# A change to a kernel

A Trainium2 kernel in raw Bass. Each change is traced through the code before it is run; then its result is given, and at the end why.

## The inputs

The reference program's inputs, by name, type and shape:

~~~text
x: float32 [8, 256, 128]
ctx_1024: float32 [8, 256, 128]
mask_BxS2_bf1: bool [8, 256]
L0_xattn_w_q: float32 [128, 128]
L0_xattn_w_k: float32 [128, 128]
L0_xattn_w_v: float32 [128, 128]
L0_xattn_w_o: float32 [128, 128]
L0_ffn_w_gate: int32 [384, 128]
L0_ffn_w_up: int32 [384, 128]
L0_ffn_w_down: int32 [128, 384]
~~~

## The kernel

This version passes the check below. Parts that the changes do not touch are left out, as marked.

~~~python
from contextlib import ExitStack
import concourse.bass as bass
from concourse import mybir
F32 = mybir.dt.float32
BF16 = mybir.dt.bfloat16
I32 = mybir.dt.int32
U8 = mybir.dt.uint8
ALU = mybir.AluOpType
ACT = mybir.ActivationFunctionType
AX = mybir.AxisListType
P = 128
HEADS = 16
DK = 8
PARTS = 3
PRODUCTS = 6
Q_GROUPS = ((2, 1, 3), (1, 4, 2), (0, 1, 1))
K_GROUPS = ((0, 1, 3), (3, 2, 2), (4, 1, 1))
SPREAD = DK * PRODUCTS
MASK_ROW = SPREAD
SHIFT_ROW = MASK_ROW + 1
MAX_ROWS = MASK_ROW + 1
ROWS = SHIFT_ROW + 2
HALF_ROWS = 64
RING = 16
LANES = 4
QUADS = HEADS // LANES
VCOLS = 32
V_RING = 4
WEIGHT_SCALE = 1.0 / 127.0
EPS = 1e-5
ONES_PAIR = 1.0 + 0x3F80 / 2.0**23
def build(nc, x, ctxT, mask, wkq_in, wvo_in, wff_in, out):
    _, B, TT, D = x.shape
    S = TT * P
    HALF = HEADS // 2
    CH = 3
    LAST = B - 1
    SCALE = float(DK) ** -0.5
    with ExitStack() as ctx:
        def sb(name, shape, dt):
            return ctx.enter_context(nc.sbuf_tensor(name, shape, dt))
        def bank(name):
            return ctx.enter_context(nc.psum_tensor(name, [P, 512], F32))
        def sem(name):
            return ctx.enter_context(nc.semaphore(name))
        score_bank = [bank(f"score_bank{i}") for i in range(2)]
        max_bank = [bank(f"max_bank{i}") for i in range(2)]
        pv_bank, post_bank, ffn_bank, prep_bank = (bank(f"{n}_bank") for n in ("pv", "post", "ffn", "prep"))
        k_rows = [nc.dram_tensor(f"k_rows{b}", [SPREAD, HEADS * S], BF16, kind="Internal") for b in range(B)]
        q_rows = [nc.dram_tensor(f"q_rows{b}", [SPREAD, HEADS * S], BF16, kind="Internal") for b in range(B)]
# ... lines 51 to 56 left out
        wff = sb("wff", [P, CH * 3, P], F32)
# ... lines 58 to 62 left out
        x1 = sb("x1", [P, B, TT, D], F32)
# ... lines 64 to 76 left out
        stats2 = sb("stats2", [P, TT, 6], F32)
        moments2 = sb("moments2", [P, TT, 2], F32)
        var2 = sb("var2", [P, TT], F32)
        rstd2 = sb("rstd2", [P, TT], F32)
        xn2 = sb("xn2", [P, TT, D], F32)
        xn2_t = sb("xn2_t", [P, S], F32)
        neg_max = sb("neg_max", [P, 2, TT, HEADS], F32)
        max_parts = sb("max_parts", [P, 2, TT, 2, HALF], BF16)
        max_t = [sb(f"max_t{g}", [2 * HALF, S], BF16) for g in range(2)]
        probs = sb("probs", [P, RING, TT, S], F32)
        pv_t = sb("pv_t", [P, 2, S], F32)
        recip = sb("recip", [P, 4 * LANES, 2], F32)
        attn = sb("attn", [P, TT, 2, LANES, 2, DK], F32)
        attn_t = sb("attn_t", [P, S], F32)
        tanh = sb("tanh", [P, 2, S], F32)
        gated = sb("gated", [P, 2, S], F32)
        hidden = sb("hidden", [P, CH, S], F32)
        x_in = [sem(f"x_in{i}") for i in range(3)]
        ctx_in = [sem(f"ctx_in{i}") for i in range(4)]
        wkq_loaded, wvo_loaded, wff_loaded, mask_loaded = (sem(f"{w}_loaded") for w in ("wkq", "wvo", "wff", "mask"))
        k_bounced = [sem(f"k_bounced{b}") for b in range(B)]
        q_bounced = [sem(f"q_bounced{b}") for b in range(B)]
        k_spread = [sem(f"k_spread{b}") for b in range(B)]
        q_spread = [sem(f"q_spread{b}") for b in range(B)]
        k_half, q_half = ([sem(f"{n}_half{g}") for g in range(2)] for n in "kq")
        shift_spread = [[sem(f"shift_spread{b}_{g}") for g in range(2)] for b in range(B)]
        stored = sem("stored")
        ident_zero, ident_ready, consts_ready = sem("ident_zero"), sem("ident_ready"), sem("consts_ready")
        q_filled, k_filled = [sem(f"q_filled{i}") for i in range(2)], [sem(f"k_filled{i}") for i in range(2)]
        v_zero, v_filled = sem("v_zero"), sem("v_filled")
        mask_sub, mask_ready = sem("mask_sub"), sem("mask_ready")
        table_loaded, wff_ready = sem("table_loaded"), sem("wff_ready")
        k_proj, q_proj, kq_proj, v_proj = sem("k_proj"), sem("q_proj"), sem("kq_proj"), sem("v_proj")
        xn1_turned, xn2_turned = sem("xn1_turned"), sem("xn2_turned")
        scores_ready, max_scores_ready = sem("scores_ready"), sem("max_scores_ready")
        max_turned, pv_done, pv_turned = sem("max_turned"), sem("pv_done"), sem("pv_turned")
        attn_turned, attn_proj = sem("attn_turned"), sem("attn_proj")
        gate_up, down_done = sem("gate_up"), sem("down_done")
        probs_ready, pv_copied = sem("probs_ready"), sem("pv_copied")
# ... lines 116 to 124 left out
        gated_done, hidden_done, y_done = sem("gated_done"), sem("hidden_done"), sem("y_done")
        rstd1_done, xn1_done, rstd2_done, xn2_done = (sem(n) for n in ("rstd1_done", "xn1_done", "rstd2_done",
                                                                       "xn2_done"))
# ... lines 128 to 132 left out
        def rows(ops, b, n):
            first = HALF_ROWS * (b % 2)
            return ops[(b // 2) % 2][first:first + n]
        def x_wait(eng, b):
            eng.wait_ge(x_in[min(b, 2)], 16)
        def ctx_wait(eng, b):
            eng.wait_ge(ctx_in[(0, 1, 2, 2, 3, 3, 3, 3)[b]], 16)
        def from_dram(eng, b, side):
            dram, ops, wrote, landed = ((q_rows, q_ops, q_bounced, q_spread), (k_rows, k_ops, k_bounced, k_spread))[side]
            eng.wait_ge(wrote[b], 16 * PARTS)
            if b >= 4:
                eng.wait_ge(scores_ready, HEADS * (b - 3))
            eng.dma_start(rows(ops, b, SPREAD).rearrange("r h s -> r (h s)"), dram[b].ap()).then_inc(landed[b], 16)
        def half_from_dram(eng, side, g):
            dram, ops, landed = ((q_rows, q_ops, q_half), (k_rows, k_ops, k_half))[side]
            eng.dma_start(rows(ops, 0, SPREAD)[:, HALF * g:HALF * (g + 1)].rearrange("r h s -> r (h s)"),
                          dram[0].ap()[:, HALF * S * g:HALF * S * (g + 1)]).then_inc(landed[g], 16)
        def spread_mask(eng, b):
            first = HALF_ROWS * (b % 2) + MASK_ROW
            eng.dma_start(k_ops[(b // 2) % 2][first:first + 1],
                          mask_bias[b:b + 1, :].rearrange("o (n s) -> o n s", n=1).broadcast_to([1, HEADS, S]))\
                .then_inc(k_spread[b], 16)
        @block.sync
        def _(sp):
            def to_dram(b, side, part):
                dram, groups, landed = ((q_rows, Q_GROUPS, q_bounced), (k_rows, K_GROUPS, k_bounced))[side]
                first, stride, n = groups[part]
                of = kq_parts[:, b % 2, part, S * (1 - side):S * (2 - side)]
                to = dram[b].ap()
                row = HEADS * S
                sp.dma_start(bass.AP(to.tensor, first * DK * row, [(S, P), (stride * DK * row, n), (1, S)]),
                             bass.AP(of.tensor, of.offset, [of.ap[0], (0, n), of.ap[1]])).then_inc(landed[b], 16)
            def spread_shift(b, g):
                first = HALF_ROWS * (b % 2) + SHIFT_ROW
                sp.wait_ge(max_t_ready, 2 * b + g + 1)
                sp.dma_start(q_ops[(b // 2) % 2][first:first + 2, HALF * g:HALF * (g + 1)], max_t[g][:, :])\
                    .then_inc(shift_spread[b][g], 16)
            def store(b):
                sp.wait_ge(y_done, b + 1)
                sp.dma_start(out[:, b], y[:, b]).then_inc(stored, 16)
            sp.dma_start(ctx_all[:, 0], ctxT[:, 0]).then_inc(ctx_in[0], 16)
            sp.dma_start(x_all[:, 0], x[:, 0]).then_inc(x_in[0], 16)
# ... lines 175 to 204 left out
                    for side in (1, 0):
                        for part, done in enumerate((part1_done, part2_done, part3_done)):
                            sp.wait_ge(done, b + 1)
                            to_dram(b + 2, side, part)
                if b >= 3:
                    store(b - 3)
                if b + 2 < B:
                    if b == 0:
                        sp.wait_ge(k_filled[1], 1)
                        sp.wait_ge(q_filled[1], 1)
                    from_dram(sp, b + 2, 1)
                    spread_mask(sp, b + 2)
                    from_dram(sp, b + 2, 0)
                if b + 1 < B:
                    spread_shift(b + 1, 0)
            for b in range(B - 3, B):
                store(b)
            sp.wait_ge(stored, 16 * B)
        @block.tensor
        def _(pe):
            def scores(b, k, t):
                n = HEADS * b + k
                if t == 0:
                    if k % HALF == 0:
                        pe.wait_ge(shift_spread[b][k // HALF], 16)
                    if n >= 2:
                        pe.wait_ge(probs_ready, n - 1)
                mm = pe.matmul(score_bank[k % 2][:, t * S:(t + 1) * S], rows(k_ops, b, ROWS)[:, k, t * P:(t + 1) * P],
                               rows(q_ops, b, ROWS)[:, k, :], start=True, stop=True)
                if t == TT - 1:
                    mm.then_inc(scores_ready, 1)
            def max_scores(b, k, t):
                n = HEADS * b + k
                if t == 0:
                    if b == 0 and k % HALF == 0:
                        pe.wait_ge(k_spread[0], 16)
                        pe.wait_ge(k_half[k // HALF], 16)
# ... lines 242 to 250 left out
                if t == TT - 1:
                    mm.then_inc(max_scores_ready, 1)
            def turn_xn1(b, to):
                pe.wait_ge(xn1_done, b + 1)
                for t in range(TT):
                    mm = pe.transpose(to[:, t * P:(t + 1) * P], xn1[:, t], ident[:, :])
                mm.then_inc(xn1_turned, 1)
            def project_k(b, to):
                ctx_wait(pe, b)
                return pe.matmul(to, wkq[:, 0], ctx_all[:, b], start=True, stop=True)
            def project_q(b, to):
                pe.wait_ge(xn1_t_ready, b + 1)
                return pe.matmul(to, wkq[:, 1], xn1_t[:, :], start=True, stop=True)
            def project_v(b, to):
                for t in range(TT):
                    mm = pe.matmul(to[:, t * P:(t + 1) * P], ctx_all[:, b, t * P:(t + 1) * P], wvo[:, 0],
                                   start=True, stop=True)
                mm.then_inc(v_proj, 1)
            def turn_max(b, g, to):
                pe.wait_ge(max_part2, 2 * b + g + 1)
                turned = to[:, :].bitcast(BF16)
                for t in range(TT):
                    mm = pe.transpose(turned[0:2 * HALF, t * P:(t + 1) * P],
                                      max_parts[:, g, t].rearrange("p i h -> p (i h)"), ident_bf[:, :])
                mm.then_inc(max_turned, 1)
            def times_v(b, quad):
                pe.wait_ge(probs_ready, HEADS * b + LANES * (quad + 1))
                if quad == 0:
                    pe.wait_ge(v_ready, b + 1)
                    if b:
                        pe.wait_ge(pv_copied, b)
                g, s = quad // 2, quad % 2
                for t in range(TT):
                    for lane in range(LANES):
                        mm = pe.matmul(pv_bank[VCOLS * lane:VCOLS * (lane + 1), g * S:(g + 1) * S],
                                       v_ops[b % V_RING][:, t, LANES * g + lane, s],
                                       probs[:, (LANES * quad + lane) % RING, t],
                                       start=quad == 0 and t == 0, stop=quad == QUADS - 1 and t == TT - 1,
                                       skip_group_check=True)
                mm.then_inc(pv_done, 1)
            def turn_pv(b):
                pe.wait_ge(pv_copied, b + 1)
                if b == 0:
                    pe.wait_ge(max_t_ready, 1)
                else:
                    pe.wait_ge(xn2_t_ready, b)
                for t in range(TT):
                    for g in range(2):
                        n = 2 * t + g
                        mm = pe.transpose(post_bank[:, n * P:(n + 1) * P], pv_t[:, g, t * P:(t + 1) * P], ident[:, :])
                mm.then_inc(pv_turned, 1)
            def turn_attn(b):
                pe.wait_ge(attn_done, b + 1)
                for t in range(TT):
                    mm = pe.transpose(post_bank[:, t * P:(t + 1) * P],
                                      attn[:, t].rearrange("p g l s d -> p (g l s d)"), ident[:, :])
                mm.then_inc(attn_turned, 1)
            def project_attn(b):
                pe.wait_ge(attn_t_ready, b + 1)
                for t in range(TT):
                    mm = pe.matmul(post_bank[:, t * P:(t + 1) * P], attn_t[:, t * P:(t + 1) * P], wvo[:, 1],
                                   start=True, stop=True)
                mm.then_inc(attn_proj, 1)
            def turn_xn2(b):
                pe.wait_ge(xn2_done, b + 1)
                for t in range(TT):
                    mm = pe.transpose(post_bank[:, t * P:(t + 1) * P], xn2[:, t], ident[:, :])
                mm.then_inc(xn2_turned, 1)
            def project_gate(b, c, to):
                pe.wait_ge(xn2_t_ready, b + 1)
                pe.matmul(to[:, 0:S], wff[:, 2 * c], xn2_t[:, :], start=True, stop=True)
            def project_up(b, c, to):
                pe.matmul(to[:, S:2 * S], wff[:, 2 * c + 1], xn2_t[:, :], start=True, stop=True).then_inc(gate_up, 1)
            def project_gate_up(b, c, to):
                project_gate(b, c, to)
                project_up(b, c, to)
            def project_down(b, t, to):
                pe.wait_ge(hidden_done, CH * (b + 1))
                for c in range(CH):
                    mm = pe.matmul(to[:, t * P:(t + 1) * P], hidden[:, c, t * P:(t + 1) * P], wff[:, 2 * CH + c],
                                   start=c == 0, stop=c == CH - 1)
                if t == TT - 1:
                    mm.then_inc(down_done, 1)
            def both(b, k):
                for n in (k, k + 1):
                    for t in range(TT):
                        scores(b, n, t)
                        if b < LAST:
                            max_scores(b + 1, n, t)
            def keep_warm(n, to):
                for _ in range(n):
                    pe.matmul(to[:, 0:P], ident_bf[:, :], ident_bf[:, :], start=True, stop=True)
            def max_head(b, k):
                for t in range(TT):
                    max_scores(b, k, t)
            pe.wait_ge(ident_ready, 2)
            keep_warm(18, pv_bank)
            pe.wait_ge(wkq_loaded, 16)
            project_k(0, score_bank[0][:, 0:S]).then_inc(k_proj, 1)
            project_k(1, max_bank[0][:, 0:S]).then_inc(k_proj, 1)
            keep_warm(16, pv_bank)
            turn_xn1(0, score_bank[1])
            keep_warm(6, pv_bank)
            project_q(0, ffn_bank[:, 0:S]).then_inc(q_proj, 1)
            pe.wait_ge(wvo_loaded, 16)
            project_v(0, post_bank)
# ... lines 357 to 363 left out
            for k in range(HEADS):
# ... lines 365 to 371 left out
                if k == 12:
                    pe.wait_ge(xn1_t_ready, 3)
                    project_k(2, prep_bank[:, 0:S])
                    project_q(2, prep_bank[:, S:2 * S]).then_inc(kq_proj, 1)
            pe.wait_ge(q_rest, 2)
            for b in range(LAST):
# ... lines 378 to 406 left out
                if b >= 2:
                    if b >= 3:
                        pe.wait_ge(y_done, b - 2)
                    else:
                        pe.wait_ge(wff_ready, 1)
                    project_gate_up(b - 2, 0, ffn_bank)
                both(b, 6)
                if prep:
                    pe.wait_ge(xn1_t_ready, b + 4)
                    project_k(b + 3, prep_bank[:, 0:S])
                    project_q(b + 3, prep_bank[:, S:2 * S]).then_inc(kq_proj, 1)
                if b >= 1:
                    turn_attn(b - 1)
# ... lines 420 to 429 left out
                if b >= 2:
                    pe.wait_ge(hidden_done, CH * (b - 2) + 1)
                    project_gate_up(b - 2, 1, ffn_bank)
                both(b, 12)
                times_v(b, 1)
                if prep:
                    pe.wait_ge(max_t_ready, 2 * b + 3)
                    project_v(b + 3, prep_bank)
                both(b, 14)
                if b >= 2:
                    pe.wait_ge(hidden_done, CH * (b - 2) + 2)
                    project_gate_up(b - 2, 2, ffn_bank)
                times_v(b, 2)
            b = LAST
            both(b, 0)
            turn_xn2(b - 2)
            pe.wait_ge(max_t_ready, 2 * b + 1)
            turn_max(b, 1, prep_bank)
            times_v(b - 1, 3)
            both(b, 2)
            project_down(b - 3, 0, ffn_bank)
            project_down(b - 3, 1, ffn_bank)
            both(b, 4)
            turn_pv(b - 1)
            pe.wait_ge(max_done, HEADS * B)
            project_gate_up(b - 2, 0, max_bank[0])
            both(b, 6)
            project_gate_up(b - 2, 1, max_bank[1])
            turn_attn(b - 1)
            both(b, 8)
            times_v(b, 0)
            pe.wait_ge(y_done, b - 2)
            project_gate_up(b - 2, 2, ffn_bank)
            project_attn(b - 1)
            both(b, 10)
            times_v(b, 1)
            both(b, 12)
            project_down(b - 2, 0, max_bank[0])
            project_down(b - 2, 1, max_bank[0])
            turn_xn2(b - 1)
            both(b, 14)
            times_v(b, 2)
            project_gate_up(b - 1, 0, max_bank[1])
            times_v(b, 3)
            project_gate_up(b - 1, 1, ffn_bank)
            pe.wait_ge(max_t_ready, 2 * B)
            project_gate_up(b - 1, 2, prep_bank)
            turn_pv(b)
            turn_attn(b)
            pe.wait_ge(y_done, b - 1)
            project_down(b - 1, 0, max_bank[0])
            project_down(b - 1, 1, max_bank[0])
            project_attn(b)
            keep_warm(44, pv_bank)
            turn_xn2(b)
            keep_warm(6, pv_bank)
            pe.wait_ge(probs_ready, HEADS * B)
            project_gate_up(b, 0, score_bank[0])
            project_gate_up(b, 1, score_bank[1])
            project_gate_up(b, 2, max_bank[1])
            keep_warm(12, pv_bank)
            project_down(b, 0, ffn_bank)
            project_down(b, 1, ffn_bank)
        @block.scalar
        def _(act):
            def exp(b, k):
                n = HEADS * b + k
                if k % LANES == 0 and n >= RING:
                    act.wait_ge(pv_done, n // LANES - RING // LANES + 1)
                act.wait_ge(scores_ready, n + 1)
                act.activation(probs[:, k % RING].rearrange("p t s -> p (t s)"), score_bank[k % 2][:, :], ACT.Exp,
                               scale=SCALE).then_inc(probs_ready, 1)
            def copy_max_t(b, g, of):
                act.wait_ge(max_turned, 2 * b + g + 1)
                if b:
                    act.wait_ge(shift_spread[b - 1][g], 16)
                act.activation(max_t[g][:, :], of[:, :].bitcast(BF16)[0:2 * HALF, 0:S], ACT.Copy)\
                    .then_inc(max_t_ready, 1)
            def copy_pv(b):
                act.wait_ge(pv_done, QUADS * (b + 1))
                if b:
                    act.wait_ge(pv_turned, b)
                act.activation(pv_t[:, :, :].rearrange("p g s -> p (g s)"), pv_bank[:, :], ACT.Copy)\
                    .then_inc(pv_copied, 1)
            def copy_attn_t(b):
                act.wait_ge(attn_turned, b + 1)
                if b:
                    act.wait_ge(attn_proj, b)
                act.activation(attn_t[:, :], post_bank[:, 0:S], ACT.Copy).then_inc(attn_t_ready, 1)
            def copy_xn1_t(b, of):
                act.wait_ge(xn1_turned, b + 1)
                if b:
                    if b <= 2:
                        act.wait_ge(q_proj, b)
                    else:
                        act.wait_ge(kq_proj, b - 2)
                act.activation(xn1_t[:, :], of[:, 0:S], ACT.Copy).then_inc(xn1_t_ready, 1)
            def copy_xn2_t(b):
                act.wait_ge(xn2_turned, b + 1)
                if b:
                    act.wait_ge(gate_up, CH * b)
                act.activation(xn2_t[:, :], post_bank[:, 0:S], ACT.Copy).then_inc(xn2_t_ready, 1)
            def copy_kq(b):
                act.wait_ge(kq_proj, b - 1)
                if b > 2:
                    act.wait_ge(rest_done, b - 2)
                act.activation(kq_f[:, :], prep_bank[:, :], ACT.Copy).then_inc(kq_copied, 1)
            def part1(b, part, proj, of, lo, done):
                act.wait_ge(proj, b + 1)
                act.activation(kq_parts[:, b, part, lo:lo + S], of, ACT.Copy).then_inc(done, 1)
            def place_v(b, of):
                act.wait_ge(v_proj, b + 1)
                if b < V_RING:
                    act.wait_ge(v_filled, b + 1)
                else:
                    act.wait_ge(pv_done, QUADS * (b - V_RING + 1))
                to = v_ops[b % V_RING][:, :, :, :, :]
                act.activation(bass.AP(to.tensor, to.offset, [to.ap[0], (2 * VCOLS, TT * HEADS // 2), (VCOLS + DK, 2),
                                                              (1, DK)]),
                               of[:, 0:TT * D].rearrange("p (n s d) -> p n s d", s=2, d=DK), ACT.Copy)\
                    .then_inc(v_ready, 1)
            def gate_tanh(b, c, of):
                n = CH * b + c
                act.wait_ge(gate_up, n + 1)
                if n >= 2:
                    act.wait_ge(gated_done, n - 1)
                act.activation(tanh[:, n % 2], of[:, 0:S], ACT.Tanh, scale=0.5 * WEIGHT_SCALE).then_inc(tanh_ready, 1)
            act.dma_start(wkq[:, :, :], wkq_in).then_inc(wkq_loaded, 16)
            act.dma_start(wvo[:, :, :], wvo_in).then_inc(wvo_loaded, 16)
# ... lines 559 to 585 left out
            act.wait_ge(wff_loaded, 16)
            act.activation(wff[:, :, :], wff_int[:, :, :], ACT.Copy).then_inc(wff_ready, 1)
            for b in range(LAST):
                exp(b, 0)
# ... lines 590 to 609 left out
                if b >= 1:
                    copy_attn_t(b - 1)
                exp(b, 8)
                exp(b, 9)
                copy_max_t(b + 1, 0, prep_bank)
                exp(b, 10)
                exp(b, 11)
                if b >= 2:
                    gate_tanh(b - 2, 1, ffn_bank)
                exp(b, 12)
                exp(b, 13)
                if b + 3 < B:
                    place_v(b + 3, prep_bank)
                exp(b, 14)
                exp(b, 15)
                if b >= 2:
                    gate_tanh(b - 2, 2, ffn_bank)
            b = LAST
            exp(b, 0)
            exp(b, 1)
            copy_xn2_t(b - 2)
            copy_max_t(b, 1, prep_bank)
            exp(b, 2)
            exp(b, 3)
            copy_pv(b - 1)
            exp(b, 4)
            exp(b, 5)
            gate_tanh(b - 2, 0, max_bank[0])
            exp(b, 6)
            exp(b, 7)
            copy_attn_t(b - 1)
            gate_tanh(b - 2, 1, max_bank[1])
            exp(b, 8)
            exp(b, 9)
            gate_tanh(b - 2, 2, ffn_bank)
            for k in range(10, 14):
                exp(b, k)
            copy_xn2_t(b - 1)
            exp(b, 14)
            exp(b, 15)
            gate_tanh(b - 1, 0, max_bank[1])
            copy_pv(b)
            gate_tanh(b - 1, 1, ffn_bank)
            gate_tanh(b - 1, 2, prep_bank)
            copy_attn_t(b)
            copy_xn2_t(b)
            gate_tanh(b, 0, score_bank[0])
            gate_tanh(b, 1, score_bank[1])
            gate_tanh(b, 2, max_bank[1])
        @block.vector
        def _(dve):
            def head_max(b, k):
                dve.wait_ge(max_scores_ready, HEADS * b + k + 1)
                dve.tensor_reduce(neg_max[:, b % 2, :, k], max_bank[k % 2][:, :].rearrange("p (t s) -> p t s", t=TT),
                                  AX.X, ALU.max, negate=True).then_inc(max_done, 1)
            def parts_of_max(b, g):
                of = neg_max[:, b % 2, :, HALF * g:HALF * (g + 1)]
                dve.wait_ge(max_done, HEADS * b + HALF * (g + 1))
                dve.tensor_copy(max_parts[:, g, :, 0], of).then_inc(max_part1, 1)
                dve.wait_ge(max_part1, 2 * b + g + 1)
                dve.tensor_tensor(max_parts[:, g, :, 1], of, max_parts[:, g, :, 0], ALU.subtract)\
                    .then_inc(max_part2, 1)
            def stats_of_x(b):
                x_wait(dve, b)
                for t in range(TT):
                    ins = dve.bn_stats(stats1[:, b, t], x_all[:, b, t])
                ins.then_inc(stats1_done, 1)
            def moments_of_x(b):
                dve.wait_ge(stats1_done, b + 1)
                for t in range(TT):
                    ins = dve.bn_aggr(moments1[:, b, t], stats1[:, b, t])
                ins.then_inc(moments1_done, 1)
            def eps_of_x(b):
                dve.wait_ge(moments1_done, b + 1)
                dve.tensor_scalar(var1[:, TT * b:TT * (b + 1)], moments1[:, b, :, 1], EPS, None, ALU.add)\
                    .then_inc(var1_done, 1)
            def normalise_x(b):
                dve.wait_ge(rstd1_done, b + 1)
                if b:
                    dve.wait_ge(xn1_turned, b)
                for t in range(TT):
                    n = TT * b + t
                    ins = dve.tensor_scalar(xn1[:, t], x_all[:, b, t], moments1[:, b, t, 0:1], rstd1[:, n:n + 1],
                                            ALU.subtract, ALU.mult)
                ins.then_inc(xn1_done, 1)
            def rest(b, part1, of, to, lo, done):
                dve.wait_ge(part1, b + 1)
                dve.tensor_tensor(to[:, lo:lo + S], of, kq_parts[:, b, 0, lo:lo + S], ALU.subtract).then_inc(done, 1)
            def part3(part2, lo, done):
                dve.wait_ge(part2, 1)
                dve.tensor_tensor(kq_parts[:, 0, 2, lo:lo + S], kq_rest[:, lo:lo + S], kq_parts[:, 0, 1, lo:lo + S],
                                  ALU.subtract).then_inc(done, 1)
            def reciprocals(b):
                dve.wait_ge(pv_turned, b + 1)
                turned = post_bank[:, :].rearrange("p (n c) -> p n c", c=VCOLS)
                dve.reciprocal(recip[:, :, :], turned[:, :, 2 * DK:2 * DK + 2]).then_inc(recip_done, 1)
            def normalise(b):
                dve.wait_ge(recip_done, b + 1)
                turned = post_bank[:, :].rearrange("p (n c) -> p n c", c=VCOLS)
                n = 2 * TT * LANES
                dve.tensor_tensor(attn[:, :, :, :, :, :].rearrange("p t g l s d -> p (t g l) s d"),
                                  turned[:, :, 0:2 * DK].rearrange("p n (s d) -> p n s d", s=2),
                                  recip[:, :, :].rearrange("p n (s o) -> p n s o", o=1).broadcast_to([P, n, 2, DK]),
                                  ALU.mult).then_inc(attn_done, 1)
            def residual(b):
                dve.wait_ge(attn_proj, b + 1)
                dve.tensor_tensor(x1[:, b], post_bank[:, 0:TT * D].rearrange("p (t d) -> p t d", t=TT), x_all[:, b],
                                  ALU.add).then_inc(x1_done, 1)
            def stats_of_x1(b):
                dve.wait_ge(x1_done, b + 1)
                for t in range(TT):
                    ins = dve.bn_stats(stats2[:, t], x1[:, b, t])
                ins.then_inc(stats2_done, 1)
            def moments_of_x1(b):
                dve.wait_ge(stats2_done, b + 1)
                if b:
                    dve.wait_ge(xn2_done, b)
                for t in range(TT):
                    ins = dve.bn_aggr(moments2[:, t], stats2[:, t])
                ins.then_inc(moments2_done, 1)
            def eps_of_x1(b):
                dve.wait_ge(moments2_done, b + 1)
                dve.tensor_scalar(var2[:, :], moments2[:, :, 1], EPS, None, ALU.add).then_inc(var2_done, 1)
            def hide(b, c, of):
                n = CH * b + c
                dve.wait_ge(tanh_ready, n + 1)
                dve.scalar_tensor_tensor(out=gated[:, n % 2], in0=tanh[:, n % 2], scalar=1.0, in1=of[:, 0:S],
                                         op0=ALU.add, op1=ALU.mult).then_inc(gated_done, 1)
                dve.wait_ge(gated_done, n + 1)
                dve.tensor_tensor(hidden[:, c], of[:, S:2 * S], gated[:, n % 2], ALU.mult).then_inc(hidden_done, 1)
            def output(b, of):
                dve.wait_ge(down_done, b + 1)
                dve.scalar_tensor_tensor(out=y[:, b], in0=of[:, 0:TT * D].rearrange("p (t d) -> p t d", t=TT),
                                         scalar=0.5 * WEIGHT_SCALE**3, in1=x1[:, b], op0=ALU.mult, op1=ALU.add)\
                    .then_inc(y_done, 1)
            def fill_q(i):
                dve.memset(q_ops[i][:, :, :].rearrange("p h s -> p (h s)").bitcast(F32), ONES_PAIR)\
                    .then_inc(q_filled[i], 1)
            fill_q(0)
            fill_q(1)
            stats_of_x(0)
            moments_of_x(0)
            eps_of_x(0)
            rest(0, k_part1, score_bank[0][:, 0:S], kq_rest, 0, k_rest)
            part3(k_part2, 0, k0_part3)
            normalise_x(0)
            stats_of_x(1)
            moments_of_x(1)
            eps_of_x(1)
            rest(1, k_part1, max_bank[0][:, 0:S], kq_f, 0, k_rest)
            dve.wait_ge(mask_loaded, 16)
            dve.tensor_scalar(mask_f[:, :], mask_u8[:, :], -1.0, 3e38, ALU.add, ALU.mult).then_inc(mask_sub, 1)
            normalise_x(1)
            rest(0, q_part1, ffn_bank[:, 0:S], kq_rest, S, q_rest)
            dve.wait_ge(mask_sub, 1)
            dve.tensor_scalar(mask_bias[:, :], mask_f[:, :], 1e3, None, ALU.mult).then_inc(mask_ready, 1)
            part3(q_part2, S, q0_part3)
            stats_of_x(2)
# ... lines 768 to 778 left out
            for b in range(LAST):
# ... lines 780 to 804 left out
                    residual(b - 1)
                    stats_of_x1(b - 1)
                head_max(b + 1, 10)
                head_max(b + 1, 11)
                if b >= 1:
                    moments_of_x1(b - 1)
                    eps_of_x1(b - 1)
                head_max(b + 1, 12)
                head_max(b + 1, 13)
                if b >= 2:
                    hide(b - 2, 1, ffn_bank)
                head_max(b + 1, 14)
                head_max(b + 1, 15)
            b = LAST
            hide(b - 3, 2, ffn_bank)
            output(b - 3, ffn_bank)
            reciprocals(b - 1)
            normalise(b - 1)
            hide(b - 2, 0, max_bank[0])
            hide(b - 2, 1, max_bank[1])
            residual(b - 1)
            stats_of_x1(b - 1)
            moments_of_x1(b - 1)
            eps_of_x1(b - 1)
            hide(b - 2, 2, ffn_bank)
            output(b - 2, max_bank[0])
            hide(b - 1, 0, max_bank[1])
            hide(b - 1, 1, ffn_bank)
            reciprocals(b)
            normalise(b)
            hide(b - 1, 2, prep_bank)
            residual(b)
            stats_of_x1(b)
            moments_of_x1(b)
            eps_of_x1(b)
            output(b - 1, max_bank[0])
            dve.wait_ge(rstd2_done, B)
            dve.wait_ge(xn2_turned, b)
            for t in range(TT):
                ins = dve.tensor_scalar(xn2[:, t], x1[:, b, t], moments2[:, t, 0:1], rstd2[:, t:t + 1],
                                        ALU.subtract, ALU.mult)
            ins.then_inc(xn2_done, 1)
            hide(b, 0, score_bank[0])
            hide(b, 1, score_bank[1])
            hide(b, 2, max_bank[1])
            output(b, ffn_bank)
        @block.gpsimd
        def _(pool):
            def root_of_x(b):
                pool.wait_ge(var1_done, b + 1)
                pool.tensor_tensor(rstd1[:, TT * b:TT * (b + 1)], var1[:, TT * b:TT * (b + 1)],
                                   minus_half[:, TT * b:TT * (b + 1)], ALU.pow).then_inc(rstd1_done, 1)
            def normalise_x(b):
                pool.wait_ge(rstd1_done, b + 1)
                pool.wait_ge(xn1_turned, b)
                for t in range(TT):
                    n = TT * b + t
                    ins = pool.tensor_scalar(xn1[:, t], x_all[:, b, t], moments1[:, b, t, 0:1], rstd1[:, n:n + 1],
                                             ALU.subtract, ALU.mult)
                ins.then_inc(xn1_done, 1)
            def part3_of_1(part2, lo, done):
                pool.wait_ge(part2, 2)
                pool.tensor_tensor(kq_parts[:, 1, 2, lo:lo + S], kq_f[:, lo:lo + S], kq_parts[:, 1, 1, lo:lo + S],
                                   ALU.subtract).then_inc(done, 1)
            def split_kq(b):
                pool.wait_ge(kq_copied, b - 1)
                pool.wait_ge(k_bounced[b - 2], 16 * PARTS)
                pool.wait_ge(q_bounced[b - 2], 16 * PARTS)
                pool.tensor_copy(kq_parts[:, b % 2, 0], kq_f[:, :]).then_inc(part1_done, 1)
                pool.wait_ge(part1_done, b - 1)
                pool.tensor_tensor(kq_rest[:, :], kq_f[:, :], kq_parts[:, b % 2, 0], ALU.subtract)\
                    .then_inc(rest_done, 1)
                pool.wait_ge(rest_done, b - 1)
                pool.tensor_copy(kq_parts[:, b % 2, 1], kq_rest[:, :]).then_inc(part2_done, 1)
            def part3_kq(b):
                pool.wait_ge(part2_done, b - 1)
                pool.tensor_tensor(kq_parts[:, b % 2, 2], kq_rest[:, :], kq_parts[:, b % 2, 1], ALU.subtract)\
                    .then_inc(part3_done, 1)
            def parts_of_max(b, g):
                of = neg_max[:, b % 2, :, HALF * g:HALF * (g + 1)]
                pool.wait_ge(max_done, HEADS * b + HALF * (g + 1))
                pool.tensor_copy(max_parts[:, g, :, 0], of).then_inc(max_part1, 1)
                pool.wait_ge(max_part1, 2 * b + g + 1)
                pool.tensor_tensor(max_parts[:, g, :, 1], of, max_parts[:, g, :, 0], ALU.subtract)\
                    .then_inc(max_part2, 1)
            def root_of_x1(b):
                pool.wait_ge(var2_done, b + 1)
                pool.tensor_tensor(rstd2[:, :], var2[:, :], minus_half[:, 0:TT], ALU.pow).then_inc(rstd2_done, 1)
            def normalise_x1(b):
                pool.wait_ge(rstd2_done, b + 1)
                if b:
                    pool.wait_ge(xn2_turned, b)
                for t in range(TT):
                    ins = pool.tensor_scalar(xn2[:, t], x1[:, b, t], moments2[:, t, 0:1], rstd2[:, t:t + 1],
                                             ALU.subtract, ALU.mult)
                ins.then_inc(xn2_done, 1)
            def fill_v(i):
                to = v_ops[i][:, :, :, :, :]
                pool.memset(to, 0.0).then_inc(v_zero, 1)
                pool.wait_ge(v_zero, i + 1)
                pool.memset(bass.AP(to.tensor, to.offset + 2 * DK, [to.ap[0], (2 * VCOLS, TT * HEADS // 2),
                                                                    (VCOLS + 1, 2)]), 1.0).then_inc(v_filled, 1)
# ... lines 907 to 928 left out
            fill_v(3)
            for b in range(LAST):
                if b + 3 < B:
                    normalise_x(b + 3)
                parts_of_max(b + 1, 0)
                if b + 3 < B:
                    split_kq(b + 3)
                    part3_kq(b + 3)
                if b + 4 < B:
                    root_of_x(b + 4)
                if b >= 1:
                    root_of_x1(b - 1)
                    normalise_x1(b - 1)
                parts_of_max(b + 1, 1)
            root_of_x1(LAST - 1)
            normalise_x1(LAST - 1)
            root_of_x1(LAST)
INPUTS = ("x", "ctxT", "mask", "w_kq", "w_vo", "w_ff")
def kernel(x, ctx_1024, mask_BxS2_bf1, L0_xattn_w_q, L0_xattn_w_k, L0_xattn_w_v, L0_xattn_w_o, L0_ffn_w_gate,
           L0_ffn_w_up, L0_ffn_w_down):
    import concourse.bacc as bacc
    import numpy as np
    from concourse.bass_utils import run_bass_kernel_spmd
    def by_place(w):
        w = np.asarray(w)
        return w.reshape(HEADS, DK, w.shape[1]).transpose(2, 1, 0).reshape(w.shape[1], HEADS * DK)
    def by_lane(w):
        w = np.asarray(w)
        return w.reshape(-1, 2, 2, LANES, DK).transpose(0, 1, 3, 2, 4).reshape(w.shape)
    xs, ctx = np.asarray(x), np.asarray(ctx_1024)
    batches, tokens, width = xs.shape
    gate, up, down = (np.asarray(w) for w in (L0_ffn_w_gate, L0_ffn_w_up, L0_ffn_w_down))
    chunks = gate.shape[0] // P
    by_row = xs.reshape(batches, P, tokens // P, width).transpose(1, 0, 2, 3)
    gate_up = np.stack([gate, up]).reshape(2, chunks, P, -1).transpose(3, 1, 0, 2).reshape(P, 2 * chunks, P)
    arrays = {
        "x": by_row,
        "ctxT": ctx.transpose(2, 0, 1),
        "mask": np.asarray(mask_BxS2_bf1).view(np.uint8),
        "w_kq": np.stack([by_place(L0_xattn_w_k), by_place(L0_xattn_w_q)], axis=1),
        "w_vo": np.stack([by_lane(np.asarray(L0_xattn_w_v).T), by_lane(np.asarray(L0_xattn_w_o)).T], axis=1),
        "w_ff": np.concatenate([gate_up, down.reshape(-1, chunks, P).transpose(2, 1, 0)], axis=1),
    }
    arrays = {name: np.ascontiguousarray(a) for name, a in arrays.items()}
    nc = bacc.Bacc("TRN2", target_bir_lowering=False, num_devices=1)
    aps = [nc.dram_tensor(name, arrays[name].shape, mybir.dt.from_np(arrays[name].dtype), kind="ExternalInput").ap()
           for name in INPUTS]
    out = nc.dram_tensor("out", by_row.shape, F32, kind="ExternalOutput").ap()
    build(nc, *aps, out)
    r = run_bass_kernel_spmd(nc, [arrays], core_ids=[0])
    return r.results[0]["out"].transpose(1, 0, 2, 3).reshape(xs.shape)
~~~

## The check

Each version is built for the chip and then run in the instruction-level simulator with its race detector on. The run must end, and the outputs must be finite and agree with the reference within bounds. A version can fail by a data race, a semaphore race, a deadlock, NaN or inf, wrong values, a read of memory that it has not written, or a refusal by the build. The simulator fills memory that was never written with NaN and refuses most reads of bytes that still belong to an earlier tile.

## Change 1, to the kernel above

~~~diff
--- before.py
+++ after.py
@@ -90,7 +90,7 @@
         attn_t = sb("attn_t", [P, S], F32)
         tanh = sb("tanh", [P, 2, S], F32)
         gated = sb("gated", [P, 2, S], F32)
-        hidden = sb("hidden", [P, CH, S], F32)
+        hidden = sb("hidden", [P, 2, CH, S], F32)
         x_in = [sem(f"x_in{i}") for i in range(3)]
         ctx_in = [sem(f"ctx_in{i}") for i in range(4)]
         wkq_loaded, wvo_loaded, wff_loaded, mask_loaded = (sem(f"{w}_loaded") for w in ("wkq", "wvo", "wff", "mask"))
@@ -217,9 +217,12 @@
                     from_dram(sp, b + 2, 0)
                 if b + 1 < B:
                     spread_shift(b + 1, 0)
-            for b in range(B - 3, B):
+            for b in range(B - 3, LAST):
                 store(b)
-            sp.wait_ge(stored, 16 * B)
+            for t in range(TT):
+                sp.wait_ge(y_done, B + t)
+                sp.dma_start(out[:, LAST, t], y[:, LAST, t]).then_inc(stored, 16)
+            sp.wait_ge(stored, 16 * (B + 1))
         @block.tensor
         def _(pe):
             def scores(b, k, t):
@@ -327,10 +330,19 @@
             def project_down(b, t, to):
                 pe.wait_ge(hidden_done, CH * (b + 1))
                 for c in range(CH):
-                    mm = pe.matmul(to[:, t * P:(t + 1) * P], hidden[:, c, t * P:(t + 1) * P], wff[:, 2 * CH + c],
+                    mm = pe.matmul(to[:, t * P:(t + 1) * P], hidden[:, b % 2, c, t * P:(t + 1) * P], wff[:, 2 * CH + c],
                                    start=c == 0, stop=c == CH - 1)
                 if t == TT - 1:
                     mm.then_inc(down_done, 1)
+            def project_down_by_chunk(b, to):
+                for c in range(CH):
+                    pe.wait_ge(hidden_done, CH * b + c + 1)
+                    for t in range(TT):
+                        mm = pe.matmul(to[:, t * P:(t + 1) * P], hidden[:, b % 2, c, t * P:(t + 1) * P],
+                                       wff[:, 2 * CH + c], start=c == 0 and t == 0, stop=c == CH - 1,
+                                       skip_group_check=True)
+                        if c == CH - 1:
+                            mm.then_inc(down_done, 1)
             def both(b, k):
                 for n in (k, k + 1):
                     for t in range(TT):
@@ -447,49 +459,49 @@
             turn_max(b, 1, prep_bank)
             times_v(b - 1, 3)
             both(b, 2)
+            turn_pv(b - 1)
             project_down(b - 3, 0, ffn_bank)
             project_down(b - 3, 1, ffn_bank)
             both(b, 4)
-            turn_pv(b - 1)
+            turn_attn(b - 1)
             pe.wait_ge(max_done, HEADS * B)
             project_gate_up(b - 2, 0, max_bank[0])
             both(b, 6)
+            project_attn(b - 1)
             project_gate_up(b - 2, 1, max_bank[1])
-            turn_attn(b - 1)
             both(b, 8)
             times_v(b, 0)
             pe.wait_ge(y_done, b - 2)
             project_gate_up(b - 2, 2, ffn_bank)
-            project_attn(b - 1)
             both(b, 10)
+            turn_xn2(b - 1)
             times_v(b, 1)
             both(b, 12)
-            project_down(b - 2, 0, max_bank[0])
-            project_down(b - 2, 1, max_bank[0])
-            turn_xn2(b - 1)
+            times_v(b, 2)
             both(b, 14)
-            times_v(b, 2)
-            project_gate_up(b - 1, 0, max_bank[1])
+            pe.wait_ge(hidden_done, CH * (b - 2) + 1)
+            project_gate_up(b - 1, 0, max_bank[0])
             times_v(b, 3)
-            project_gate_up(b - 1, 1, ffn_bank)
+            pe.wait_ge(hidden_done, CH * (b - 2) + 2)
+            project_gate_up(b - 1, 1, max_bank[1])
+            turn_pv(b)
+            pe.wait_ge(hidden_done, CH * (b - 2) + 3)
+            project_gate_up(b - 1, 2, ffn_bank)
+            turn_attn(b)
             pe.wait_ge(max_t_ready, 2 * B)
-            project_gate_up(b - 1, 2, prep_bank)
-            turn_pv(b)
-            turn_attn(b)
-            pe.wait_ge(y_done, b - 1)
-            project_down(b - 1, 0, max_bank[0])
-            project_down(b - 1, 1, max_bank[0])
+            project_down(b - 2, 0, prep_bank)
             project_attn(b)
-            keep_warm(44, pv_bank)
+            project_down(b - 2, 1, prep_bank)
+            pe.wait_ge(probs_ready, HEADS * B)
             turn_xn2(b)
-            keep_warm(6, pv_bank)
-            pe.wait_ge(probs_ready, HEADS * B)
             project_gate_up(b, 0, score_bank[0])
             project_gate_up(b, 1, score_bank[1])
-            project_gate_up(b, 2, max_bank[1])
-            keep_warm(12, pv_bank)
-            project_down(b, 0, ffn_bank)
-            project_down(b, 1, ffn_bank)
+            pe.wait_ge(hidden_done, CH * (b - 1) + 1)
+            project_gate_up(b, 2, max_bank[0])
+            pe.wait_ge(pv_copied, B)
+            project_down(b - 1, 0, pv_bank)
+            project_down(b - 1, 1, pv_bank)
+            project_down_by_chunk(b, ffn_bank)
         @block.scalar
         def _(act):
             def exp(b, k):
@@ -629,33 +641,31 @@
             exp(b, 1)
             copy_xn2_t(b - 2)
             copy_max_t(b, 1, prep_bank)
-            exp(b, 2)
-            exp(b, 3)
             copy_pv(b - 1)
-            exp(b, 4)
-            exp(b, 5)
+            for k in range(2, 6):
+                exp(b, k)
+            copy_attn_t(b - 1)
             gate_tanh(b - 2, 0, max_bank[0])
             exp(b, 6)
             exp(b, 7)
-            copy_attn_t(b - 1)
             gate_tanh(b - 2, 1, max_bank[1])
             exp(b, 8)
             exp(b, 9)
             gate_tanh(b - 2, 2, ffn_bank)
-            for k in range(10, 14):
+            exp(b, 10)
+            exp(b, 11)
+            copy_xn2_t(b - 1)
+            for k in range(12, 16):
                 exp(b, k)
-            copy_xn2_t(b - 1)
-            exp(b, 14)
-            exp(b, 15)
-            gate_tanh(b - 1, 0, max_bank[1])
+            gate_tanh(b - 1, 0, max_bank[0])
             copy_pv(b)
-            gate_tanh(b - 1, 1, ffn_bank)
-            gate_tanh(b - 1, 2, prep_bank)
+            gate_tanh(b - 1, 1, max_bank[1])
             copy_attn_t(b)
+            gate_tanh(b - 1, 2, ffn_bank)
             copy_xn2_t(b)
             gate_tanh(b, 0, score_bank[0])
             gate_tanh(b, 1, score_bank[1])
-            gate_tanh(b, 2, max_bank[1])
+            gate_tanh(b, 2, max_bank[0])
         @block.vector
         def _(dve):
             def head_max(b, k):
@@ -736,12 +746,19 @@
                 dve.scalar_tensor_tensor(out=gated[:, n % 2], in0=tanh[:, n % 2], scalar=1.0, in1=of[:, 0:S],
                                          op0=ALU.add, op1=ALU.mult).then_inc(gated_done, 1)
                 dve.wait_ge(gated_done, n + 1)
-                dve.tensor_tensor(hidden[:, c], of[:, S:2 * S], gated[:, n % 2], ALU.mult).then_inc(hidden_done, 1)
+                dve.tensor_tensor(hidden[:, b % 2, c], of[:, S:2 * S], gated[:, n % 2], ALU.mult).then_inc(hidden_done, 1)
             def output(b, of):
                 dve.wait_ge(down_done, b + 1)
                 dve.scalar_tensor_tensor(out=y[:, b], in0=of[:, 0:TT * D].rearrange("p (t d) -> p t d", t=TT),
                                          scalar=0.5 * WEIGHT_SCALE**3, in1=x1[:, b], op0=ALU.mult, op1=ALU.add)\
                     .then_inc(y_done, 1)
+            def normalise_x1(b):
+                dve.wait_ge(rstd2_done, b + 1)
+                dve.wait_ge(xn2_turned, b)
+                for t in range(TT):
+                    ins = dve.tensor_scalar(xn2[:, t], x1[:, b, t], moments2[:, t, 0:1], rstd2[:, t:t + 1],
+                                            ALU.subtract, ALU.mult)
+                ins.then_inc(xn2_done, 1)
             def fill_q(i):
                 dve.memset(q_ops[i][:, :, :].rearrange("p h s -> p (h s)").bitcast(F32), ONES_PAIR)\
                     .then_inc(q_filled[i], 1)
@@ -817,37 +834,37 @@
                 head_max(b + 1, 15)
             b = LAST
             hide(b - 3, 2, ffn_bank)
-            output(b - 3, ffn_bank)
             reciprocals(b - 1)
             normalise(b - 1)
+            output(b - 3, ffn_bank)
             hide(b - 2, 0, max_bank[0])
-            hide(b - 2, 1, max_bank[1])
             residual(b - 1)
             stats_of_x1(b - 1)
             moments_of_x1(b - 1)
             eps_of_x1(b - 1)
+            hide(b - 2, 1, max_bank[1])
+            normalise_x1(b - 1)
             hide(b - 2, 2, ffn_bank)
-            output(b - 2, max_bank[0])
-            hide(b - 1, 0, max_bank[1])
-            hide(b - 1, 1, ffn_bank)
+            hide(b - 1, 0, max_bank[0])
             reciprocals(b)
             normalise(b)
-            hide(b - 1, 2, prep_bank)
+            hide(b - 1, 1, max_bank[1])
             residual(b)
             stats_of_x1(b)
             moments_of_x1(b)
             eps_of_x1(b)
-            output(b - 1, max_bank[0])
-            dve.wait_ge(rstd2_done, B)
-            dve.wait_ge(xn2_turned, b)
-            for t in range(TT):
-                ins = dve.tensor_scalar(xn2[:, t], x1[:, b, t], moments2[:, t, 0:1], rstd2[:, t:t + 1],
-                                        ALU.subtract, ALU.mult)
-            ins.then_inc(xn2_done, 1)
+            hide(b - 1, 2, ffn_bank)
+            normalise_x1(b)
+            output(b - 2, prep_bank)
             hide(b, 0, score_bank[0])
             hide(b, 1, score_bank[1])
-            hide(b, 2, max_bank[1])
-            output(b, ffn_bank)
+            hide(b, 2, max_bank[0])
+            output(b - 1, pv_bank)
+            for t in range(TT):
+                dve.wait_ge(down_done, B + t)
+                dve.scalar_tensor_tensor(out=y[:, b, t], in0=ffn_bank[:, t * D:(t + 1) * D],
+                                         scalar=0.5 * WEIGHT_SCALE**3, in1=x1[:, b, t], op0=ALU.mult, op1=ALU.add)\
+                    .then_inc(y_done, 1)
         @block.gpsimd
         def _(pool):
             def root_of_x(b):
@@ -941,7 +958,6 @@
                     normalise_x1(b - 1)
                 parts_of_max(b + 1, 1)
             root_of_x1(LAST - 1)
-            normalise_x1(LAST - 1)
             root_of_x1(LAST)
 INPUTS = ("x", "ctxT", "mask", "w_kq", "w_vo", "w_ff")
 def kernel(x, ctx_1024, mask_BxS2_bf1, L0_xattn_w_q, L0_xattn_w_k, L0_xattn_w_v, L0_xattn_w_o, L0_ffn_w_gate,
~~~

### Trace

1. Hunks, in order.
- H1: `hidden` becomes [P, 2, CH, S].
- H2: sync: the last batch is stored per t; waits `y_done >= B + t`; final wait `stored >= 16 * (B + 1)`.
- H3: `project_down` reads `hidden[:, b % 2]`; new `project_down_by_chunk` (`hidden_done`, `down_done`, start flags).
- H4: PE tail reordered; banks max_bank, ffn_bank, prep_bank, pv_bank, post_bank, score_bank; `keep_warm` and `y_done >= b - 1` removed.
- H5: ACT tail reordered, new banks for `gate_tanh`.
- H6: `hide` writes `hidden[:, b % 2]`; DVE gains `normalise_x1`.
- H7: DVE tail reordered; last output split per t.
- H8: Pool loses `normalise_x1(LAST - 1)`.

2. Numbers. `ctx_wait` has eight entries: B = 8, LAST = 7. `score_bank[...][:, :]` is read as TT·S = 512 with S = 128·TT, so TT = 2, S = 256, D = 128. `max_scores` is partly left out; `both` skips it for b = LAST. The start of the PE, DVE and sync loop bodies is left out too. H1 adds 3·256·4 = 3072 bytes per partition; the total cannot be formed.

3. H2. `output` runs for batches 0..6: y_done reaches 7; the per-t outputs make 8 and 9. Sync waits 8 and 9 for t = 0, 1. DMAs: 7 + 2 = 9, 144 = 16·(B + 1). Only the full total is awaited, so sharing `stored` is harmless. `down_done` likewise: batches 0..6 give 7, the chunked form 8 and 9.

4. H3 flags. One `start` (c = 0, t = 0) for the whole of ffn_bank. The Trainium skill, page "PSUM — Partial Sum Buffer", states that a first matmul clears the written-bits of the whole bank on the quadrants written, and that later groups on disjoint columns then overwrite. So c = 0, t = 1 overwrites columns 128..255, and c = 1, 2 accumulate. No other matmul enters ffn_bank in between. The sums are right.

5. H3/H7, the end of the chunked group. Is ffn_bank read while PE still writes it? PE at c = 2 issues t = 0 into `to[:, 0:128]` with `mm.then_inc(down_done, 1)` (value 8), then t = 1 into `to[:, 128:256]` (value 9). Both wait only on `hidden_done >= 24`, placed before t = 0. DVE: `dve.wait_ge(down_done, B + t)` with t = 0 passes at 8 and reads `ffn_bank[:, 0:128]`, all 128 partitions. ffn_bank is [P, 512] fp32, 2 KiB per partition, a single bank. The t = 1 matmul writes columns 128..255 of that bank, all four quadrants. Between the DVE read of t = 0 and that matmul no semaphore runs either way: DVE waits for 9 only on its next trip, and PE waits for no `y_done`. The same PSUM page states that two engines on one bank and quadrant collide even at disjoint columns, and that guards go by bank, not address. The old code raised `down_done` only `if t == TT - 1`, which closed this. The pair is unordered on every schedule: a PSUM bank conflict.

6. Deadlock, early tail. PE `turn_pv(6)` needs pv_copied 7; ACT `copy_pv(6)` needs pv_done 28 from `times_v(6, 3)`, issued before it. `both(7, 2)` needs probs_ready 113, 114 from `exp(7, 0)`, `exp(7, 1)`, ahead of the copy. `project_down(4, ·)` needs hidden_done 15 from `hide(4, 2)`, first in the DVE tail. `turn_attn(6)` needs `normalise(6)`, which needs pv_turned 7, earlier on PE. `both(7, 6)` needs `exp(7, 4)`, `exp(7, 5)`, which precede `copy_attn_t(6)`. `project_attn(6)` gets attn_t_ready 7 from there. `y_done >= 5` comes from `output(4)`. No cycle.

7. Deadlock, middle. `turn_xn2(6)` needs xn2_done 7 from DVE `normalise_x1(6)`, behind `hide(5, 1)`, which needs `gate_tanh(5, 1)` after `exp(7, 7)`; gate_up comes before `both(7, 8)`. Pool supplies rstd2_done 7 through `root_of_x1(6)`. `copy_xn2_t(6)` needs gate_up 18, done. `times_v(7, 2)` needs probs_ready 124 = `exp(7, 11)`. `both(7, 14)` needs 125, 126, after `copy_xn2_t(6)`, whose xn2_turned 7 is earlier. `times_v(7, 3)` needs 128; `exp(7, 12)` needs pv_done 28. All are met.

8. Deadlock, end. `turn_pv(7)` needs `copy_pv(7)`, behind `gate_tanh(6, 0)` (gate_up 19, gated_done 17), available. `turn_attn(7)` needs `normalise(7)`, behind `hide(6, 0)`. `copy_attn_t(7)` sits behind `gate_tanh(6, 1)` (gate_up 20, gated_done 18). `turn_xn2(7)` needs `normalise_x1(7)`, behind `hide(6, 2)`: `gate_tanh(6, 2)` needs gate_up 21 and gated_done 19. `project_down(6, ·)` needs hidden_done 21. `hide(7, c)` follow `output(5)`, down_done 6, earlier on PE. `output(6)` precedes the per-t loop, down_done 7. The run can end.

9. Bank reuse.
- max_bank[0]: gate (6,0) after `hidden_done >= 16`, the last read by `hide(5, 0)`; gate (7,2) after 19 = `hide(6, 0)`.
- max_bank[1]: gate (6,1) after 17.
- ffn_bank: gate (5,2) after y_done 5; gate (6,2) after 18; the chunked group after 22, above the 21 of `hide(6, 2)`.
- prep_bank: `max_t_ready >= 16` covers `copy_max_t(7, 1)`; `output(5)` waits down_done 6, raised on t = 1.
- pv_bank: `pv_copied >= 8`; score banks: `probs_ready >= 128`.
- post_bank: `turn_xn2(6)` follows `residual(6)` through x1_done, stats, var2, rstd2 and xn2_done; `turn_pv(7)` waits xn2_t_ready 7; `turn_pv(6)` waits 6.
Each has its wait.

10. `hidden` halves. `hide(6, 0)` overwrites half 0, last read by `project_down(4, ·)`; `output(4)` waited down_done 5 earlier on DVE, and tanh_ready follows a later matmul. `hide(7, 0)` overwrites half 1, read by `project_down(5, ·)`; `output(5)` with down_done 6 stands before it, and gate_up 22 comes from a later matmul. The page "TensorE: Matmul & The Clock Gate" states that matmuls complete in program order. Writer and reader both index `b % 2`.

11. `xn2_done` moves from Pool to DVE at value 7. Could two increments meet one wait? DVE's `moments_of_x1(6)` waits xn2_done 6 before it, so Pool's sixth increment is ordered first. `normalise_x1(6)` waits xn2_turned 6 before overwriting `xn2`. `rstd2` is rewritten by `root_of_x1(7)` after var2_done 8, behind `moments_of_x1(7)` waiting xn2_done 7. The operands match the removed DVE block, all SBUF fp32.

12. Weighing. Counts, flags, reuse and liveness close. One fault remains, step 5: the DVE read of ffn_bank columns 0..127 at down_done 8 has no order against the last matmul into columns 128..255 of the same bank. The lack of order holds on every schedule. The forecast is a race report for a PSUM bank conflict at the very end of the run; a pass would need the detector to judge by address alone.

Verdict before the run: it fails with a data race (chance of passing: 22 in 100).

### Result

The version failed with a data race.

~~~text
PsumBankConflict: PSUM bank conflict (core 0): DVE READ(ffn_bank) and the earlier PE WRITE(ffn_bank) both use PSUM bank 6, partitions 0-31, and nothing orders them: the earlier instruction is PE instruction #1174 and engine DVE is only synchronized with PE instructions through #1173.
Prior Instruction I-1951 :  PE Matmult out=[dt.float32@ffn_bank_set+128:[[512, 128], [1, 128]]] in=[dt.float32@wff_set+1024:[[1152, 128], [1, 128]], dt.float32@hidden_set+1408:[[1536, 128], [1, 128]]] start_tensor_calc=False stop_tensor_calc=True tile_size=(128, 128) tile_position=(0, 0)  update:S[down_done]++1
Current Instruction I-3110 : DVE TensorScalarPtr wait:S[down_done]>=8 out=[dt.float32@y_set+1792:[[2048, 128], [1, 128]]] in=[dt.float32@ffn_bank_set:[[512, 128], [1, 128]], 0.00000024409497637892914, dt.float32@x1_set+1792:[[2048, 128], [1, 128]]] op0=AluOpType.mult reverse0=False op1=AluOpType.add reverse1=False apply_transpose=False is_tensor_scalar_addr=False is_scalar_tensor_tensor=True is_tensor_tensor_scan=False negate_second_output=False  update:S[y_done]++1
~~~

## Trying a fix

Step 5 found this fault: I-3110 waits for `down_done` 8 and reads ffn_bank, bank 6, while PE #1174 writes it at +128; DVE is synchronized only through #1173. A repair must separate the halves by bank; waiting for 9 would serialise them, so t = 1 takes prep_bank.

~~~diff
--- before.py
+++ after.py
@@ -339,6 +339,6 @@
                     pe.wait_ge(hidden_done, CH * b + c + 1)
                     for t in range(TT):
-                        mm = pe.matmul(to[:, t * P:(t + 1) * P], hidden[:, b % 2, c, t * P:(t + 1) * P],
-                                       wff[:, 2 * CH + c], start=c == 0 and t == 0, stop=c == CH - 1,
+                        mm = pe.matmul(to[t][:, 0:P], hidden[:, b % 2, c, t * P:(t + 1) * P],
+                                       wff[:, 2 * CH + c], start=c == 0, stop=c == CH - 1,
                                        skip_group_check=True)
                         if c == CH - 1:
@@ -502,5 +502,5 @@
             project_down(b - 1, 0, pv_bank)
             project_down(b - 1, 1, pv_bank)
-            project_down_by_chunk(b, ffn_bank)
+            project_down_by_chunk(b, (ffn_bank, prep_bank))
         @block.scalar
         def _(act):
@@ -863,5 +863,5 @@
             for t in range(TT):
                 dve.wait_ge(down_done, B + t)
-                dve.scalar_tensor_tensor(out=y[:, b, t], in0=ffn_bank[:, t * D:(t + 1) * D],
+                dve.scalar_tensor_tensor(out=y[:, b, t], in0=(ffn_bank, prep_bank)[t][:, 0:D],
                                          scalar=0.5 * WEIGHT_SCALE**3, in1=x1[:, b, t], op0=ALU.mult, op1=ALU.add)\
                     .then_inc(y_done, 1)
~~~

At `down_done` 8 only prep_bank still has a write to come, and its read waits for 9. Each bank now gets its own start at c = 0, so no stale sum is added. The new risk is reuse of prep_bank: `hidden_done` 22 comes from `hide(7, 0)`, behind `output(5)`, its last reader. No count or allocation changes. The earlier run stopped near its end, so only final values remain unseen; a pass is likely. Chance of passing: 91 in 100.

The patched version passed the check.

The pass confirms that the build, the race detector and the value check accept one bank per tile; the patched version was not run on a chip. The patch cures the fault and gives up no overlap, taking only prep_bank for the tail. It leaves `skip_group_check=True`. "so only final values remain unseen" is false: the t = 1 read and the last two stores had not run either.

## Why change 1 failed

The rule that decides the case is from the Trainium skill, page "PSUM — Partial Sum Buffer": two engines on one bank and quadrant collide even at disjoint columns, so guards go by bank. The kernel before the change was protected by `if t == TT - 1`, which raised `down_done` after the bank's last write. By that page a chip raises a collision error and can return wrong data if the accesses overlap in time.

The trace in hindsight. Step 5 decided it, and it holds. The result settles the doubt of step 12: for this pair of engines in PSUM the detector judges by bank, not by address. Step 2 inferred B = 8, TT = 2 and D = 128; the wait value 8, the offset `y_set+1792` = 7·256 and the run `[1, 128]` of that output agree with them. Steps 6 to 11 took the counts at entry to the tail from loop bodies partly left out; the patched version keeps those lines and passed. Step 4's single-start flags never reached a value check, since the patched version gives each bank its own start.

To carry over. When a change moves a completion increment from the last matmul into a PSUM bank to each column slice, check that each later matmul into that bank and the quadrants read is either covered by the reader's wait value or itself ordered after the read. Disjoint columns of one bank and quadrant do not separate two engines.
